# A change to a kernel

A Trainium2 kernel in raw Bass. Each change is traced through the code before it is run; then its result is given, and at the end why.

## The inputs

From the reference program:

~~~python
kernel_name = 'mk_adj_ffn_d1_adj_r2_2ec9cd'
~~~

The reference program's inputs, by name, type and shape:

~~~text
x: float32 [4096, 128]
adj: int32 [4096, 4096]
L0_gnn_inlayer2: float32 [4096, 128]
L0_gnn_W: float32 [128, 128]
L0_gnn_b: float32 [128]
L0_gnn_w1: float32 [128]
L0_gnn_b1: float32 [1]
L0_gnn_w2: float32 [128]
L0_gnn_b2: float32 [1]
L0_ffn_gate_w: float32 [128, 8]
L0_ffn_gate_b: float32 [8]
L0_ffn_W1: float32 [8, 128, 256]
L0_ffn_b1: float32 [8, 256]
L0_ffn_W2: float32 [8, 256, 128]
L0_ffn_b2: float32 [8, 128]
~~~

## The kernel

This version passes the check below. Parts that the changes do not touch are left out, as marked.

~~~python
from contextlib import ExitStack
import concourse.bass as bass
from concourse import mybir
P = 128
ALU = mybir.AluOpType
ACT = mybir.ActivationFunctionType
F32 = mybir.dt.float32
F16 = mybir.dt.float16
U8 = mybir.dt.uint8
U32 = mybir.dt.uint32
I32 = mybir.dt.int32
AX_X = mybir.AxisListType.X
# ... lines 13 to 16 left out
X_SCALE = 1024.0
W_SCALE = 256.0
C_SCALE = 64.0
def gnn_moe_kernel(nc, x, adj, in2, gnn_w, gnn_b, gnn_w1, gnn_b1, gnn_w2, gnn_b2,
                   gate_w, gate_b, W1, b1, W2, b2, out):
    N, D = x.shape
    E, _, H = W1.shape
    NK = N // P
    ST = 512
    NS = N // ST
    TS = ST // P
    Q = 4
    QJ = N // Q
    NB = QJ // P
    PR = 64
    NP = ST // PR
    PS_ = PR // 32
    SLOTS = 4
    CR = 4
    FC = H // P
    LAG = 3
    assert D == P and NS % 2 == 0 and E % 4 == 0 and FC == 2 and NP == 2 * SLOTS
    with ExitStack() as ctx:
        def sb(name, shape, dt=F32):
            return ctx.enter_context(nc.sbuf_tensor(name, shape, dt))
        def sem(name):
            return ctx.enter_context(nc.semaphore(name))
        bank = ctx.enter_context(nc.psum_tensor("bank", [P, 8, 512], F32))
        stage = sb("stage", [P, SLOTS, PS_, QJ], I32)
        maskT = sb("maskT", [P, 2, ST // 32, NB, 32, 4], U8)
        mask = sb("mask", [P, 2, PS_, QJ], U8)
        g_row = sb("g_row", [P, N])
        Y = sb("Y", [P, NK, D])
        x2 = sb("x2", [P, NK, D])
        share1 = sb("share1", [P, N])
# ... lines 52 to 54 left out
        w1h = sb("w1h", [P, E, H], F16)
        w1l = sb("w1l", [P, E, H], F16)
        w2h = sb("w2h", [P, E * FC, D], F16)
# ... lines 58 to 64 stand in the diff
        x_j = share3[:, :].rearrange("p (k d) -> p k d", d=D)
        w1raw = share3[:, 0:E * H].rearrange("p (e f) -> p e f", e=E)
        w2raw = share3[:, E * H:2 * E * H].rearrange("p (c d) -> p c d", d=D)
        ones = sb("ones", [P, P])
        ident = sb("ident", [P, P])
        ident16 = sb("ident16", [P, P], F16)
        back = sb("back", [P, D + 2])
        W_sb = sb("W_sb", [P, D])
        w_col = sb("w_col", [P, 2])
        b_col = sb("b_col", [P, 1])
        b_rep = sb("b_rep", [P, P])
        gb12 = sb("gb12", [P, 2])
        c12 = sb("c12", [P, 2])
        G = sb("G", [P, 2])
        g1_rep = sb("g1_rep", [P, P])
        f_sb = sb("f_sb", [P, NK, 2])
        nf2 = sb("nf2", [P, NK])
        part_max = sb("part_max", [P, 3])
        all_max = sb("all_max", [P, 3])
        tmp = sb("tmp", [P, 8])
        bias_g = sb("bias_g", [P, 1])
# ... lines 86 to 91 stand in the diff
        ru = sb("ru", [P, NK])
        st1 = sb("st1", [P, NK, 6])
        mv1 = sb("mv1", [P, NK, 2])
        sd1 = sb("sd1", [P, NK])
        rs1 = sb("rs1", [P, NK])
        all_rows = sb("all_rows", [P, D + 1])
        oT = sb("oT", [P, ST])
        fin = sb("fin", [P, TS, D + 1])
        empty = sb("empty", [P, TS])
        rinv = sb("rinv", [P, TS])
        st2 = sb("st2", [P, TS, 6])
        mv2 = sb("mv2", [P, TS, 2])
        sd2 = sb("sd2", [P, TS])
        rs2 = sb("rs2", [P, TS])
        xn2 = sb("xn2", [P, TS, D])
        xs = sb("xs", [P, TS, D])
        diff = sb("diff", [P, TS])
        gate_sb = sb("gate_sb", [P, E])
        gateb_sb = sb("gateb_sb", [P, E])
        order = sb("order", [P, E])
        b1_sb = sb("b1_sb", [E * FC, P])
        b1T = sb("b1T", [P, E * FC])
        b2_sb = sb("b2_sb", [2 * E, D])
        b2h = sb("b2h", [2 * E, D], F16)
        b2l = sb("b2l", [2 * E, D], F16)
        sel = sb("sel", [2 * E, E, P], F16)
        stage32 = stage[:].rearrange("p a b c -> p (a b c)").bitcast(F32)
        h = stage32[:, 0:2 * FC * ST].rearrange("p (r f t) -> p r f t", r=2, f=FC)
        hw = stage32[:, 2 * FC * ST:4 * FC * ST].rearrange("p (r f t) -> p r f t", r=2, f=FC)
        at32 = maskT[:].rearrange("p a b c d e -> p (a b c d e)").bitcast(F32)
# ... lines 122 to 139 stand in the diff
        w_in = sem("w_in")
        adj_in = [sem(f"adj_in{i}") for i in range(SLOTS)]
        pool_const = sem("pool_const")
        pool_step = sem("pool_step")
# ... lines 144 to 149 stand in the diff
        f_ready = sem("f_ready")
        f_copied = sem("f_copied")
        pmax_ready = sem("pmax_ready")
        amax_ready = sem("amax_ready")
        bias_ready = sem("bias_ready")
        f1row_ready = sem("f1row_ready")
        grow_ready = sem("grow_ready")
        ru_exp = sem("ru_exp")
# ... lines 158 to 166 stand in the diff
        dve_step = sem("dve_step")
        conv_done = sem("conv_done")
        turned = sem("turned")
        c_ready = sem("c_ready")
        c_used = sem("c_used")
        oT_copied = sem("oT_copied")
        n_ready = sem("n_ready")
        post_step = sem("post_step")
        mv2_ready = sem("mv2_ready")
# ... lines 176 to 185 stand in the diff
        cwt_ready = sem("cwt_ready")
        cwt_copied = sem("cwt_copied")
        h_ready = sem("h_ready")
        gelu_done = sem("gelu_done")
        web_ready = sem("web_ready")
        hw_done = sem("hw_done")
# ... lines 192 to 198 left out
        def need(eng, s, v):
            if not (isinstance(v, int) and v <= 0):
                eng.wait_ge(s, v)
        def by_chunk(t):
            return t.rearrange("(q b a e) d -> q a b e d", q=Q, b=NB, a=32, e=4)
# ... lines 204 to 215 stand in the diff
                need(sp, conv_done, s * NP + p - SLOTS + 1)
                for q in range(Q):
# ... lines 218 to 228 stand in the diff
                sp.wait_ge(out_added, st + 1)
                sp.dma_start(out_v[st], out_sb).then_inc(out_free, 16)
            sp.wait_ge(out_free, 16 * NS + 1)
        @block.gpsimd
        def _(pool):
            pool.memset(ident[:], 0.0).then_inc(pool_step, 1)
            pool.memset(sel[:], 0.0).then_inc(pool_step, 1)
# ... lines 236 to 238 left out
            pool.wait_ge(pool_step, 2)
            pool.affine_select(out=ident[:], in_=ident[:], compare_op=ALU.not_equal, fill=1.0, base=0,
                               pattern=[[-1, P]], channel_multiplier=1).then_inc(pool_step, 1)
            pool.affine_select(out=sel[:], in_=sel[:], compare_op=ALU.not_equal, fill=1.0, base=0,
                               pattern=[[-1, E], [0, P]], channel_multiplier=1).then_inc(pool_step, 1)
            pool.wait_ge(pool_step, 4)
            pool.affine_select(out=sel[:], in_=sel[:], compare_op=ALU.not_equal, fill=1.0, base=-E,
                               pattern=[[-1, E], [0, P]], channel_multiplier=1).then_inc(pool_step, 1)
# ... lines 247 to 249 left out
            pool.tensor_copy(back[:, D:D + 1], ident[:, D - 1:D]).then_inc(pool_step, 1)
            pool.wait_ge(pool_step, 6)
# ... lines 252 to 271 stand in the diff
                     (w_col[:, 1:2], gnn_w2.rearrange("(p a) -> p a", a=1)),
                     (b_col[:], gnn_b.rearrange("(p a) -> p a", a=1)),
                     (gb12[:, 0:1], gnn_b1.rearrange("(p a) -> p a", a=1).partition_broadcast(P)),
                     (gb12[:, 1:2], gnn_b2.rearrange("(p a) -> p a", a=1).partition_broadcast(P)),
# ... lines 276 to 291 stand in the diff
            act.activation(u_col[:], f_sb[:, :, 1], ACT.Exp, bias=bias_u[:]).then_inc(ru_exp, 1)
# ... lines 293 to 311 stand in the diff
            def post_b(s):
# ... lines 313 to 345 stand in the diff
                    if f == 0:
                        need(act, hw_done, j - 1)
                    act.activation(h[:, e % 2, f], bank[:, 2 * (e % 2) + f, :], ACT.Gelu,
                                   bias=b1T[:, FC * e + f:FC * e + f + 1],
                                   scale=1.0 / (X_SCALE * W_SCALE)).then_inc(gelu_done, 1)
            def high(j, e):
                act.wait_ge(hw_done, j + 1)
                need(act, ffn2_done, j + 1 - HR)
                act.activation(hh[:, e % HR], hw[:, e % 2], ACT.Copy).then_inc(hh_done, 1)
            def copy_y(st):
                act.wait_ge(ffn2_done, (st + 1) * E)
# ... lines 357 to 368 stand in the diff
            copy_y(NS - 1)
        @block.vector
        def _(dve):
            steps = [0, 0]
            def link(ins):
                steps[0] += 1
                ins.then_inc(dve_step, 1)
                dve.wait_ge(dve_step, steps[0])
            dve.memset(ones[:], 1.0)
# ... lines 378 to 407 stand in the diff
            link(tt(tmp[:, 0:1], c12[:, 0:1], c12[:, 1:2], ALU.add))
            tt(tmp[:, 1:2], tmp[:, 0:1], F2, ALU.add)
            link(tt(tmp[:, 2:3], F2, NF2, ALU.add))
            link(tt(tmp[:, 3:4], tmp[:, 1:2], F1, ALU.add))
            link(tt(tmp[:, 4:5], tmp[:, 3:4], tmp[:, 2:3], ALU.max))
            link(dve.tensor_scalar(tmp[:, 5:6], tmp[:, 4:5], STEEP, None, ALU.mult))
# ... lines 414 to 425 stand in the diff
            def turn(s, p, par):
# ... lines 427 to 432 stand in the diff
                def post_link(ins):
                    n[0] += 1
# ... lines 435 to 447 stand in the diff
                for t in range(TS):
                    xt = x2[:, bass.ds(s * TS + t, 1), :].rearrange("p a d -> p (a d)")
                    ins = dve.scalar_tensor_tensor(xs[:, t], fin[:, t, 0:D], rinv[:, t:t + 1], xt, ALU.mult, ALU.add)
# ... lines 451 to 457 stand in the diff
                link_(dve.tensor_tensor(mv2[:, :, 1], st2[:, :, 2], st2[:, :, 5], ALU.add))
                dve.tensor_scalar(mv2[:, :, 0], mv2[:, :, 0], 0.5, None, ALU.mult)
                link_(dve.scalar_tensor_tensor(diff[:], diff[:], 0.25, diff[:], ALU.mult, ALU.mult))
# ... lines 461 to 485 stand in the diff
                        dve.wait_ge(turned, (s + 1) * NP)
                    if first and k == 0:
                        dve.wait_ge(grow_ready, NB)
                    need(dve, c_used, s * NK + k - CR + 1)
                    dve.scalar_tensor_tensor(
                        c[:, k % CR].rearrange("p (s i) -> p s i", i=32),
                        g_row[:, bass.ds(s * ST, ST)].rearrange("p (s i) -> p s i", i=32), r_col[:, k:k + 1],
# ... lines 493 to 549 stand in the diff
                need(dve, ffn2_done, j + 1 - HR)
                dve.tensor_tensor(hl[:, e % HR], hw[:, e % 2], hh[:, e % HR], ALU.subtract).then_inc(hl_done, 1)
# ... lines 552 to 558 stand in the diff
                    weigh(st * E + e, e)
                    if e or not first:
# ... lines 561 to 566 stand in the diff
                experts(st)
            low(NS * E - 1, E - 1)
            add_out(NS - 1)
        @block.tensor
# ... lines 571 to 642 stand in the diff
                    dst = bank[:, 2 * (e % 2) + f, :]
# ... lines 644 to 650 stand in the diff
                    need(pe, y_copied, st)
                pe.wait_ge(hl_done, j + 1)
                for f in range(FC):
# ... lines 654 to 656 left out
                    ins = mm(dst, wl, hh[:, r, f], start=False, stop=(e == E - 1 and f == FC - 1))
                ins.then_inc(ffn2_done, 1)
                if e == 0:
                    cols = bass.ds(st * ST, ST)
                    mm(dst, b2h[:], cwT[:, cols], start=False, stop=False)
                    mm(dst, b2l[:], cwT[:, cols], start=False, stop=False)
# ... lines 663 to 669 stand in the diff
                    ffn1(st * E + e, e, st)
                    if e >= LAG:
                        ffn2(st * E + e - LAG, e - LAG, st)
                    elif not first:
# ... lines 674 to 679 stand in the diff
            for e in range(E - LAG, E):
                ffn2((NS - 1) * E + e, e, NS - 1)
# ... lines 682 to 698 left out
~~~

## The check

Each version is built for the chip and then run in the instruction-level simulator with its race detector on. The run must end, and the outputs must be finite and agree with the reference within bounds. A version can fail by a data race, a semaphore race, a deadlock, NaN or inf, wrong values, a read of memory that it has not written, or a refusal by the build. The simulator fills memory that was never written with NaN and refuses most reads of bytes that still belong to an earlier tile.

## Change 1, to the kernel above

~~~diff
--- before.py
+++ after.py
@@ -58,7 +58,6 @@
         w2l = sb("w2l", [P, E * FC, D], F16)
         in2_j = share1[:, :].rearrange("p (k d) -> p k d", d=D)
         xin = in2_j
-        xnT = share1[:, :]
         in2T = share2[:, :]
         xh = share2[:, 0:N // 2].bitcast(F16)
         xl = share2[:, N // 2:N].bitcast(F16)
@@ -86,6 +85,9 @@
         bias_r = sb("bias_r", [P, 1])
         bias_u = sb("bias_u", [P, 1])
         eps = sb("eps", [P, 1])
+        nmr = sb("nmr", [P, TS])
+        gate_h = sb("gate_h", [P, E], F16)
+        gate_l = sb("gate_l", [P, E], F16)
         sig_bias = sb("sig_bias", [P, 1])
         r_col = sb("r_col", [P, NK])
         u_col = sb("u_col", [P, NK])
@@ -122,18 +124,19 @@
         HR = 4
         hh = at32[:, 0:HR * FC * ST // 2].bitcast(F16).rearrange("p (r f t) -> p r f t", r=HR, f=FC)
         hl = at32[:, HR * FC * ST // 2:HR * FC * ST].bitcast(F16).rearrange("p (r f t) -> p r f t", r=HR, f=FC)
-        gr = g_row[:, :]
+        gr = share1[:, :]
         lg = gr[:, 0:256].rearrange("p (n e) -> p n e", e=E)
         pr = gr[:, 256:512].rearrange("p (n e) -> p n e", e=E)
         code = gr[:, 512:768].rearrange("p (n e) -> p n e", e=E)
         sel1 = gr[:, 768:1024].rearrange("p (n e) -> p n e", e=E)
         sel2 = gr[:, 1024:1280].rearrange("p (n e) -> p n e", e=E)
         rowv = gr[:, 1280:1280 + 4 * NK].rearrange("p (v n) -> p v n", v=4)
-        cwT = gr[0:2 * E, 1536:1536 + N // 2].bitcast(F16)
-        cw16 = gr[:, 3584:3584 + NK * E].bitcast(F16).rearrange("p (n e) -> p n e", e=2 * E)
+        cwT = gr[0:2 * E, 1664:1664 + N // 2].bitcast(F16)
+        cw16 = gr[:, 1408:1408 + NK * E].bitcast(F16).rearrange("p (n e) -> p n e", e=2 * E)
         y_sb = c[:, 0, :]
         out_sb = c[:, 1, :].rearrange("p (t d) -> p t d", d=D)
         small_in = sem("small_in")
+        late_in = sem("late_in")
         in2_in = sem("in2_in")
         xj_in = sem("xj_in")
         xn_in = sem("xn_in")
@@ -144,6 +147,8 @@
         dve_const = sem("dve_const")
         brep_done = sem("brep_done")
         gc_done = sem("gc_done")
+        gate_split = sem("gate_split")
+        b2_split = sem("b2_split")
         g_copied = sem("g_copied")
         in2t_ready = sem("in2t_ready")
         in2t_copied = sem("in2t_copied")
@@ -158,9 +163,13 @@
         mv1_ready = sem("mv1_ready")
         sd1_ready = sem("sd1_ready")
         rs1_ready = sem("rs1_ready")
+        xc_step = sem("xc_step")
+        xc_done = sem("xc_done")
+        xin_made = sem("xin_made")
         xin_sum = sem("xin_sum")
         S_ready = sem("S_ready")
         y_rows = sem("y_rows")
+        w_step = sem("w_step")
         wsplit = sem("wsplit")
         b1_ready = sem("b1_ready")
         b1_copied = sem("b1_copied")
@@ -176,10 +185,15 @@
         sd2_ready = sem("sd2_ready")
         xn2_ready = sem("xn2_ready")
         xt_ready = sem("xt_ready")
-        xt_copied = sem("xt_copied")
+        x2_kept = sem("x2_kept")
+        nmr_ready = sem("nmr_ready")
+        lgp_ready = sem("lgp_ready")
+        lg_kept = sem("lg_kept")
         xh_ready = sem("xh_ready")
         xl_ready = sem("xl_ready")
-        lg_ready = sem("lg_ready")
+        z_ready = sem("z_ready")
+        rz_ready = sem("rz_ready")
+        route_step = sem("route_step")
         lgd_ready = sem("lgd_ready")
         pr_ready = sem("pr_ready")
         cw_ready = sem("cw_ready")
@@ -204,12 +218,18 @@
         adj_v = adj.rearrange("(t s i) (q j) -> t q i s j", s=PS_, i=32, q=Q)
         out_v = out.rearrange("(n t p) d -> n p t d", t=TS, p=P)
         dst_k = lambda t, q: t[32 * q:32 * q + 32].rearrange("a (b e) d -> a b (e d)", e=4)
-        NSMALL = 13
+        sums = bank[:, 5:8:2, :].rearrange("p b (t c) -> p b t c", c=256)
+        TURN = (2, 6)
+        ROUTE = ((0, NK - 2 * TS, 0), (NK - 2 * TS, NK, 1))
+        BA = (0, 2, 3)
         block = ctx.enter_context(nc.Block())
         @block.sync
         def _(sp):
-            for q in range(Q):
-                sp.dma_start(dst_k(in2_j, q), by_chunk(in2)[q].rearrange("a b e d -> a b (e d)")).then_inc(in2_in, 16)
+            half = NB // 2
+            for b in (0, half):
+                for q in range(Q):
+                    sp.dma_start(dst_k(in2_j, q)[:, b:b + half],
+                                 by_chunk(in2)[q].rearrange("a b e d -> a b (e d)")[:, b:b + half]).then_inc(in2_in, 16)
             for q in range(Q):
                 sp.dma_start(dst_k(x_j, q), by_chunk(x)[q].rearrange("a b e d -> a b (e d)")).then_inc(xj_in, 16)
             def load_adj(s, p):
@@ -218,11 +238,14 @@
                     sp.dma_start(stage[32 * q:32 * q + 32, p % SLOTS], adj_v[s * NP + p, q]).then_inc(adj_in[p % SLOTS], 16)
             for p in range(NP):
                 load_adj(0, p)
+            sp.dma_start(x2[:], x.rearrange("(n p) d -> p n d", p=P)).then_inc(xn_in, 16)
+            for p in range(NP):
+                load_adj(1, p)
             sp.wait_ge(y_rows, 1)
-            sp.wait_ge(xin_sum, 1)
+            sp.wait_ge(xin_made, 1)
             sp.dma_start(w1raw, W1.rearrange("e d f -> d e f")).then_inc(w_in, 16)
             sp.dma_start(w2raw, W2.rearrange("e (c f) d -> f (e c) d", c=FC)).then_inc(w_in, 16)
-            with sp.Fori(1, NS) as s:
+            with sp.Fori(2, NS) as s:
                 for p in range(NP):
                     load_adj(s, p)
             with sp.Fori(0, NS) as st:
@@ -252,20 +275,24 @@
             pool.drain().then_inc(pool_const, 1)
             pool.wait_ge(pmax_ready, 1)
             pool.partition_all_reduce(all_max[:], part_max[:], P, RMAX).then_inc(amax_ready, 1)
-            pool.wait_ge(rs1_ready, 1)
+            pool.wait_ge(xc_done, 1)
             pool.wait_ge(in2t_ready, NK // 4)
-            for k in range(NK):
-                ins = pool.tensor_scalar(xin[:, k], x_j[:, k], mv1[:, k, 0:1], rs1[:, k:k + 1],
-                                         ALU.subtract, ALU.mult)
-            ins.then_inc(pool_step, 1)
-            pool.wait_ge(pool_step, 7)
-            n, steps = NK // 2, 7
+            pool.tensor_tensor(xin, x_j, rs1[:].unsqueeze(2).to_broadcast([P, NK, D]), ALU.mult).then_inc(xin_made, 1)
+            pool.wait_ge(xin_made, 1)
+            n, steps = NK // 2, 6
             while n:
                 pool.tensor_tensor(xin[:, 0:n], xin[:, 0:n], xin[:, n:2 * n], ALU.add).then_inc(pool_step, 1)
                 steps += 1
                 pool.wait_ge(pool_step, steps)
                 n //= 2
             pool.drain().then_inc(xin_sum, 1)
+            pool.wait_ge(w_in, 32)
+            for n, (raw, hi, lo) in enumerate(((w1raw, w1h[:], w1l[:]), (w2raw, w2h[:], w2l[:]))):
+                pool.tensor_scalar(raw, raw, W_SCALE, None, ALU.mult).then_inc(w_step, 1)
+                pool.wait_ge(w_step, 2 * n + 1)
+                pool.tensor_copy(hi, raw).then_inc(w_step, 1)
+                pool.wait_ge(w_step, 2 * n + 2)
+                pool.tensor_tensor(lo, raw, hi, ALU.subtract).then_inc(wsplit, 1)
         @block.scalar
         def _(act):
             small = [(W_sb[:], gnn_w), (w_col[:, 0:1], gnn_w1.rearrange("(p a) -> p a", a=1)),
@@ -276,16 +303,22 @@
                      (gate_sb[:], gate_w), (gateb_sb[:], gate_b.rearrange("(a e) -> a e", a=1).partition_broadcast(P)),
                      (b1_sb[:], b1.rearrange("e (c f) -> (e c) f", c=FC)),
                      (b2_sb[0:E], b2), (b2_sb[E:2 * E], b2)]
-            for dst, src in small:
+            for n, (dst, src) in enumerate(small):
                 if len(src.shape) == 3:
                     src = src.rearrange("p a e -> p (a e)")
-                act.dma_start(dst, src).then_inc(small_in, 16)
-            act.dma_start(x2[:], x.rearrange("(n p) d -> p n d", p=P)).then_inc(xn_in, 16)
+                act.dma_start(dst, src).then_inc(small_in if n < 4 else late_in, 16)
+            def convert(s, p):
+                act.wait_ge(adj_in[p % SLOTS], 64 * (s * 2 + p // SLOTS + 1))
+                need(act, turned, s * NP + p - 1)
+                act.activation(mask[:, p % 2], stage[:, p % SLOTS], ACT.Sigmoid, bias=sig_bias[:],
+                               scale=1000.0).then_inc(conv_done, 1)
             for b in range(NB):
                 act.wait_ge(in2t_ready, b + 1)
-                act.activation(in2T[:, 512 * b:512 * b + 512], bank[:, 6 + b % 2, :], ACT.Copy).then_inc(in2t_copied, 1)
+                act.activation(in2T[:, 512 * b:512 * b + 512], bank[:, TURN[b % 2], :], ACT.Copy).then_inc(in2t_copied, 1)
+            act.wait_ge(dve_const, 1)
+            convert(0, 0)
+            convert(0, 1)
             act.wait_ge(mv1_ready, 1)
-            act.wait_ge(dve_const, 1)
             act.activation(sd1[:], mv1[:, :, 1], ACT.Sqrt, bias=eps[:]).then_inc(sd1_ready, 1)
             act.wait_ge(bias_ready, 1)
             act.activation(r_col[:], f_sb[:, :, 1], ACT.Exp, bias=bias_r[:], scale=-STEEP).then_inc(ru_exp, 1)
@@ -293,19 +326,10 @@
             g_nat = g_row[:, :].rearrange("p (q b a e) -> p b q a e", q=Q, b=NB, a=32, e=4)
             for b in range(NB):
                 act.wait_ge(f1row_ready, b + 1)
-                act.activation(g_nat[:, b], bank[:, 6 + b % 2, :].rearrange("p (e q a) -> p q a e", e=4, q=Q),
+                act.activation(g_nat[:, b], bank[:, TURN[b % 2], :].rearrange("p (e q a) -> p q a e", e=4, q=Q),
                                ACT.Exp, bias=bias_g[:], scale=STEEP).then_inc(grow_ready, 1)
             act.wait_ge(b1_ready, 1)
-            act.activation(b1T[:], bank[:, 4, 0:E * FC], ACT.Copy).then_inc(b1_copied, 1)
-            def convert(s, p):
-                act.wait_ge(adj_in[p % SLOTS], 64 * (s * 2 + p // SLOTS + 1))
-                need(act, turned, s * NP + p - 1)
-                act.activation(mask[:, p % 2], stage[:, p % SLOTS], ACT.Sigmoid, bias=sig_bias[:],
-                               scale=1000.0).then_inc(conv_done, 1)
-            def copy_oT(s):
-                act.wait_ge(c_used, (s + 1) * NK)
-                need(act, n_ready, s)
-                return act
+            act.activation(b1T[:], bank[:, 3, 0:E * FC], ACT.Copy).then_inc(b1_copied, 1)
             def post_a(s, par):
                 act.wait_ge(c_used, s * NK + NK)
                 act.activation(oT[:], bank[:, par, :], ACT.Copy).then_inc(oT_copied, 1)
@@ -313,33 +337,47 @@
                 act.wait_ge(mv2_ready, s + 1)
                 act.activation(sd2[:], mv2[:, :, 1], ACT.Sqrt, bias=eps[:]).then_inc(sd2_ready, 1)
             def post_c(s):
+                act.wait_ge(nmr_ready, s + 1)
+                for t in range(TS):
+                    ins = act.activation(xn2[:, t], xs[:, t], ACT.Identity, bias=nmr[:, t:t + 1], scale=rs2[:, t:t + 1])
+                ins.then_inc(xn2_ready, 1)
+                act.activation(x2[:, bass.ds(s * TS, TS), :], xs[:], ACT.Copy).then_inc(x2_kept, 1)
+            def post_d(s):
                 act.wait_ge(xt_ready, s + 1)
-                act.activation(xnT[:, bass.ds(s * ST, ST)], bank[:, 4, :], ACT.Copy).then_inc(xt_copied, 1)
+                act.activation(xh[:, bass.ds(s * ST, ST)], bank[:, 5, :], ACT.Copy, scale=X_SCALE).then_inc(xh_ready, 1)
+            def route_exp(n0, n1, r):
+                act.wait_ge(lgd_ready, r + 1)
+                act.activation(pr[:, n0:n1], lg[:, n0:n1], ACT.Exp).then_inc(pr_ready, 1)
+            def route_copy(n0, n1, r):
+                for n in range(n0, n1, 8):
+                    m = min(8, n1 - n)
+                    src = bank[0:2 * E, 7 if r else BA[n // 8], 0:m * P // 2].bitcast(F16)
+                    act.wait_ge(cwt_ready, n // 8 + 1)
+                    act.activation(cwT[:, P * n:P * (n + m)], src, ACT.Copy).then_inc(cwt_copied, 1)
             def supertile(s, par, first=False, last=False):
                 if not first:
                     post_a(s - 1, 1 - par)
                 for p in range(NP):
                     if not last:
                         convert(s + 1, p)
+                    if last and p == 0:
+                        route_exp(*ROUTE[0])
+                    if p == 2 and not first:
+                        post_b(s - 1)
                     if p == 3 and not first:
-                        post_b(s - 1)
-                    if p == 6 and not first:
                         post_c(s - 1)
-            for p in range(NP):
+                    if p == 5 and not first:
+                        post_d(s - 1)
+            act.wait_ge(conv_done, 5)
+            for p in range(5, NP):
                 convert(0, p)
             supertile(0, 0, first=True)
             with act.Fori(0, NS // 2 - 1) as i:
                 supertile(i * 2 + 1, 1)
                 supertile(i * 2 + 2, 0)
             supertile(NS - 1, 1, last=True)
+            route_copy(*ROUTE[0])
             post_a(NS - 1, 1)
-            post_b(NS - 1)
-            post_c(NS - 1)
-            act.wait_ge(lgd_ready, 1)
-            act.activation(pr, lg, ACT.Exp).then_inc(pr_ready, 1)
-            for n in range(4):
-                act.wait_ge(cwt_ready, n + 1)
-                act.activation(cwT[:, 1024 * n:1024 * n + 1024], bank[0:2 * E, n, :].bitcast(F16), ACT.Copy).then_inc(cwt_copied, 1)
             def gelu(j, e):
                 for f in range(FC):
                     act.wait_ge(h_ready, FC * j + f + 1)
@@ -357,12 +395,20 @@
                 act.activation(y_sb, bank[:, 6, :], ACT.Copy, scale=1.0 / (C_SCALE * W_SCALE)).then_inc(y_copied, 1)
             def experts(st, first=False):
                 for e in range(E):
+                    if e == LAG and not first:
+                        copy_y(st - 1)
                     gelu(st * E + e, e)
                     if e or not first:
                         high(st * E + e - 1, (e - 1) % E)
-                    if e == LAG and not first:
-                        copy_y(st - 1)
+                    if first and e == 2:
+                        post_b(NS - 1)
+                        post_c(NS - 1)
+                    if first and e == 4:
+                        post_d(NS - 1)
+                    if first and e == 6:
+                        route_exp(*ROUTE[1])
             experts(0, first=True)
+            route_copy(*ROUTE[1])
             with act.Fori(1, NS) as st:
                 experts(st)
             high(NS * E - 1, E - 1)
@@ -378,30 +424,30 @@
             dve.memset(sig_bias[:], -500.0)
             link(dve.memset(eps[:], LN_EPS))
             dve.drain().then_inc(dve_const, 1)
-            dve.wait_ge(small_in, 16 * 11)
+            dve.wait_ge(small_in, 64)
             dve.tensor_scalar(b_rep[:], ones[:], b_col[:], None, ALU.mult).then_inc(brep_done, 1)
+            dve.wait_ge(gc_done, 1)
+            dve.wait_ge(late_in, 16 * 7)
+            link(dve.tensor_copy(G[:], bank[:, 4, 0:2]))
+            dve.tensor_tensor(c12[:], bank[:, 4, 2:4], gb12[:], ALU.add)
+            link(dve.tensor_scalar(g1_rep[:], ones[:], G[:, 0:1], None, ALU.mult))
+            dve.drain().then_inc(g_copied, 1)
             dve.wait_ge(xj_in, 64)
-            for k in range(NK):
+            for k in range(NK // 2):
+                dve.bn_stats(st1[:, k], x_j[:, k])
+            dve.wait_ge(f_ready, 1)
+            dve.tensor_copy(f_sb[:], bank[:, 4, 0:2 * NK].rearrange("p (k c) -> p k c", c=2)).then_inc(f_copied, 1)
+            dve.wait_ge(f_copied, 1)
+            link(dve.tensor_scalar(nf2[:], f_sb[:, :, 1], -1.0, None, ALU.mult))
+            dve.tensor_reduce(part_max[:, 0:1], f_sb[:, :, 0], AX_X, ALU.max)
+            dve.tensor_reduce(part_max[:, 1:2], f_sb[:, :, 1], AX_X, ALU.max)
+            dve.tensor_reduce(part_max[:, 2:3], nf2[:], AX_X, ALU.max).then_inc(pmax_ready, 1)
+            for k in range(NK // 2, NK):
                 ins = dve.bn_stats(st1[:, k], x_j[:, k])
             link(ins)
             for k in range(NK):
                 ins = dve.bn_aggr(mv1[:, k], st1[:, k])
             ins.then_inc(mv1_ready, 1)
-            dve.wait_ge(gc_done, 1)
-            link(dve.tensor_copy(G[:], bank[:, 5, 0:2]))
-            dve.tensor_tensor(c12[:], bank[:, 5, 2:4], gb12[:], ALU.add)
-            link(dve.tensor_scalar(g1_rep[:], ones[:], G[:, 0:1], None, ALU.mult))
-            dve.drain().then_inc(g_copied, 1)
-            dve.wait_ge(sd1_ready, 1)
-            dve.reciprocal(rs1[:], sd1[:]).then_inc(rs1_ready, 1)
-            dve.wait_ge(rs1_ready, 1)
-            dve.wait_ge(f_ready, 1)
-            dve.tensor_copy(f_sb[:], bank[:, 5, 0:2 * NK].rearrange("p (k c) -> p k c", c=2)).then_inc(f_copied, 1)
-            dve.wait_ge(f_copied, 1)
-            link(dve.tensor_scalar(nf2[:], f_sb[:, :, 1], -1.0, None, ALU.mult))
-            dve.tensor_reduce(part_max[:, 0:1], f_sb[:, :, 0], AX_X, ALU.max)
-            dve.tensor_reduce(part_max[:, 1:2], f_sb[:, :, 1], AX_X, ALU.max)
-            dve.tensor_reduce(part_max[:, 2:3], nf2[:], AX_X, ALU.max).then_inc(pmax_ready, 1)
             dve.wait_ge(amax_ready, 1)
             F1, F2, NF2 = all_max[:, 0:1], all_max[:, 1:2], all_max[:, 2:3]
             tt = lambda o, a, b, op: dve.tensor_tensor(o, a, b, op)
@@ -414,12 +460,6 @@
             dve.scalar_tensor_tensor(bias_g[:], tmp[:, 1:2], STEEP, tmp[:, 5:6], ALU.mult, ALU.subtract)
             dve.scalar_tensor_tensor(bias_r[:], F2, STEEP, tmp[:, 5:6], ALU.mult, ALU.subtract)
             dve.tensor_scalar(bias_u[:], F2, -1.0, None, ALU.mult).then_inc(bias_ready, 1)
-            dve.wait_ge(ru_exp, 2)
-            link(tt(ru[:], rs1[:], u_col[:], ALU.mult))
-            for k in range(NK):
-                ins = dve.tensor_scalar(Y[:, k], x_j[:, k], mv1[:, k, 0:1], ru[:, k:k + 1], ALU.subtract, ALU.mult)
-            link(ins)
-            dve.tensor_copy(Y[:, :, D - 1], u_col[:]).then_inc(y_rows, 1)
             at = maskT[:].rearrange("p r s b i e -> p r s b e i")
             at32v = maskT[:].rearrange("p r s b i e -> p r s (b i e)").bitcast(U32)
             mask32 = mask[:].rearrange("p r s j -> p r (s j)").bitcast(U32)
@@ -427,6 +467,30 @@
                 dve.wait_ge(conv_done, s * NP + p + 1)
                 dve.transpose(at32v[:, par, PS_ * p:PS_ * p + PS_, :].rearrange("p s w -> p (s w)"),
                               mask32[:, p % 2]).then_inc(turned, 1)
+            def convert(p):
+                dve.wait_ge(adj_in[p % SLOTS], 64 * (p // SLOTS + 1))
+                dve.wait_ge(turned, p - 1)
+                dve.wait_ge(conv_done, p)
+                dve.tensor_scalar(mask[:, p % 2], stage[:, p % SLOTS], 0.0, None, ALU.is_gt).then_inc(conv_done, 1)
+            wide = lambda t: t.unsqueeze(2).to_broadcast([P, NK, D])
+            turn(0, 0, 0)
+            turn(0, 1, 0)
+            convert(2)
+            turn(0, 2, 0)
+            dve.tensor_tensor(x_j, x_j, wide(mv1[:, :, 0]), ALU.subtract).then_inc(xc_step, 1)
+            dve.wait_ge(sd1_ready, 1)
+            link(dve.reciprocal(rs1[:], sd1[:]))
+            dve.wait_ge(xc_step, 1)
+            dve.drain().then_inc(xc_done, 1)
+            convert(3)
+            turn(0, 3, 0)
+            dve.wait_ge(ru_exp, 2)
+            link(dve.tensor_tensor(ru[:], rs1[:], u_col[:], ALU.mult))
+            link(dve.tensor_tensor(Y[:], x_j, wide(ru[:]), ALU.mult))
+            dve.tensor_copy(Y[:, :, D - 1], u_col[:]).then_inc(y_rows, 1)
+            convert(4)
+            for p in range(4, NP):
+                turn(0, p, 0)
             POST = 8
             def post_chain(s):
                 n = [0]
@@ -435,13 +499,13 @@
                     ins.then_inc(post_step, 1)
                     dve.wait_ge(post_step, s * POST + n[0])
                 return post_link
-            sums = bank[:, 2:4, :].rearrange("p b (t c) -> p (b t) c", c=256)
             def post_a(s):
                 link_ = post_chain(s)
                 dve.wait_ge(n_ready, s + 1)
-                link_(dve.tensor_scalar(empty[:], sums[:, :, D], 0.0, None, ALU.is_equal))
+                link_(dve.tensor_scalar(empty[:].rearrange("p (b t) -> p b t", b=2), sums[:, :, :, D], 0.0, None, ALU.is_equal))
                 for t in range(TS):
-                    ins = dve.scalar_tensor_tensor(fin[:, t], all_rows[:], empty[:, t:t + 1], sums[:, t, 0:D + 1],
+                    ins = dve.scalar_tensor_tensor(fin[:, t], all_rows[:], empty[:, t:t + 1],
+                                                   sums[:, t // 2, t % 2, 0:D + 1],
                                                    ALU.mult, ALU.add)
                 link_(ins)
                 link_(dve.reciprocal(rinv[:], fin[:, :, D]))
@@ -451,7 +515,6 @@
                 link_(ins)
                 for t in range(TS):
                     ins = dve.bn_stats(st2[:, t], xs[:, t])
-                dve.tensor_copy(x2[:, bass.ds(s * TS, TS), :], xs[:])
                 link_(ins)
                 dve.tensor_tensor(diff[:], st2[:, :, 1], st2[:, :, 4], ALU.subtract)
                 dve.tensor_tensor(mv2[:, :, 0], st2[:, :, 1], st2[:, :, 4], ALU.add)
@@ -461,25 +524,47 @@
                 dve.scalar_tensor_tensor(mv2[:, :, 1], mv2[:, :, 1], 1.0 / D, diff[:], ALU.mult,
                                          ALU.add).then_inc(mv2_ready, 1)
             def post_b(s):
+                link_ = post_chain(s)
                 dve.wait_ge(sd2_ready, s + 1)
                 dve.reciprocal(rs2[:], sd2[:]).then_inc(post_step, 1)
                 dve.wait_ge(post_step, s * POST + POST)
-                for t in range(TS):
-                    ins = dve.tensor_scalar(xn2[:, t], xs[:, t], mv2[:, t, 0:1], rs2[:, t:t + 1], ALU.subtract, ALU.mult)
-                ins.then_inc(xn2_ready, 1)
+                dve.scalar_tensor_tensor(nmr[:], mv2[:, :, 0], -1.0, rs2[:], ALU.mult, ALU.mult).then_inc(nmr_ready, 1)
             def post_c(s):
                 cols = bass.ds(s * ST, ST)
-                dve.wait_ge(xt_copied, s + 1)
-                dve.tensor_scalar(xh[:, cols], xnT[:, cols], X_SCALE, None, ALU.mult).then_inc(xh_ready, 1)
                 dve.wait_ge(xh_ready, s + 1)
-                dve.scalar_tensor_tensor(xl[:, cols], xnT[:, cols], X_SCALE, xh[:, cols], ALU.mult,
+                dve.scalar_tensor_tensor(xl[:, cols], bank[:, 5, :], X_SCALE, xh[:, cols], ALU.mult,
                                          ALU.subtract).then_inc(xl_ready, 1)
-            def split_weights():
-                dve.wait_ge(w_in, 32)
-                for raw, hi, lo in ((w1raw, w1h[:], w1l[:]), (w2raw, w2h[:], w2l[:]), (b2_sb[:], b2h[:], b2l[:])):
-                    link(dve.tensor_scalar(hi, raw, W_SCALE, None, ALU.mult))
-                    ins = dve.scalar_tensor_tensor(lo, raw, W_SCALE, hi, ALU.mult, ALU.subtract)
-                ins.then_inc(wsplit, 1)
+            def post_d(s):
+                dve.wait_ge(lgp_ready, s + 1)
+                dve.scalar_tensor_tensor(lg[:, bass.ds(s * TS, TS), :], bank[:, 7, 0:TS * E].rearrange("p (t e) -> p t e", e=E),
+                                         1.0 / (X_SCALE * W_SCALE), gateb_sb[:].unsqueeze(1).to_broadcast([P, TS, E]),
+                                         ALU.mult, ALU.add).then_inc(lg_kept, 1)
+            def route_a(n0, n1, r):
+                dve.wait_ge(lg_kept, NS - 2 * (1 - r))
+                L = lg[:, n0:n1, :]
+                link(dve.tensor_reduce(rowv[:, 0, n0:n1], L, AX_X, ALU.max))
+                tt(L, L, rowv[:, 0, n0:n1].unsqueeze(2).to_broadcast([P, n1 - n0, E]), ALU.subtract).then_inc(lgd_ready, 1)
+            def route_b(n0, n1, r):
+                L, Pr, code_, s1, s2 = (t[:, n0:n1, :] for t in (lg, pr, code, sel1, sel2))
+                row = lambda v: rowv[:, v, n0:n1]
+                tok = lambda v: row(v).unsqueeze(2).to_broadcast([P, n1 - n0, E])
+                dve.wait_ge(pr_ready, r + 1)
+                dve.tensor_reduce(row(1), Pr, AX_X, ALU.add)
+                link(dve.tensor_reduce(row(2), Pr, AX_X, ALU.max))
+                for chosen, t in ((s1, Pr), (s2, L)):
+                    link(tt(code_, t, tok(2), ALU.is_equal))
+                    link(tt(code_, code_, order[:].unsqueeze(1).to_broadcast([P, n1 - n0, E]), ALU.mult))
+                    link(dve.tensor_reduce(row(3), code_, AX_X, ALU.max))
+                    link(tt(chosen, code_, tok(3), ALU.is_equal))
+                    if chosen is s1:
+                        link(dve.scalar_tensor_tensor(L, s1, -2.0, Pr, ALU.mult, ALU.add))
+                        link(dve.tensor_reduce(row(2), L, AX_X, ALU.max))
+                link(tt(s1, s1, s2, ALU.add))
+                dve.reciprocal(row(0), row(1))
+                link(tt(Pr, Pr, s1, ALU.mult))
+                link(dve.scalar_tensor_tensor(Pr, Pr, C_SCALE, tok(0), ALU.mult, ALU.mult))
+                link(dve.tensor_copy(cw16[:, n0:n1, 0:E], Pr))
+                tt(cw16[:, n0:n1, E:2 * E], Pr, cw16[:, n0:n1, 0:E], ALU.subtract).then_inc(cw_ready, 1)
             def supertile(s, par, first=False, last=False):
                 for k in range(NK):
                     if k == 0:
@@ -493,57 +578,40 @@
                         at[:, par, :, k // 4, k % 4, :], ALU.max, ALU.mult).then_inc(c_ready, 1)
                     if k % 4 == 3 and not last:
                         turn(s + 1, k // 4, 1 - par)
-                    if not first and k == 12:
+                    if not first and k == 8:
                         post_a(s - 1)
-                    if not first and k == 20:
+                    if not first and k == 14:
                         post_b(s - 1)
-                    if not first and k == 29:
+                    if not first and k == 23:
                         post_c(s - 1)
+                    if not first and k == 30:
+                        post_d(s - 1)
                     if first and k == 16:
+                        dve.wait_ge(late_in, 16 * 7)
+                        link(dve.tensor_scalar(gate_h[:], gate_sb[:], W_SCALE, None, ALU.mult))
+                        dve.scalar_tensor_tensor(gate_l[:], gate_sb[:], W_SCALE, gate_h[:], ALU.mult,
+                                                 ALU.subtract).then_inc(gate_split, 1)
+                        link(dve.tensor_scalar(b2h[:], b2_sb[:], W_SCALE, None, ALU.mult))
+                        dve.scalar_tensor_tensor(b2l[:], b2_sb[:], W_SCALE, b2h[:], ALU.mult,
+                                                 ALU.subtract).then_inc(b2_split, 1)
+                    if last and k == 3:
+                        route_a(*ROUTE[0])
+                    if last and k == 11:
+                        route_b(*ROUTE[0])
+                    if first and k == NK - 1:
+                        dve.wait_ge(S_ready, 1)
                         dve.wait_ge(xn_in, 16)
-                        split_weights()
-                        dve.wait_ge(S_ready, 1)
-                        dve.tensor_copy(all_rows[:, 0:D], bank[:, 5, 0:D]).then_inc(dve_step, 1)
-                        steps[0] += 1
-            for p in range(NP):
-                turn(0, p, 0)
+                        link(dve.tensor_copy(all_rows[:, 0:D], bank[:, 3, 0:D]))
             supertile(0, 0, first=True)
-            dve.wait_ge(dve_step, steps[0])
             with dve.Fori(0, NS // 2 - 1) as i:
                 supertile(i * 2 + 1, 1)
                 supertile(i * 2 + 2, 0)
             supertile(NS - 1, 1, last=True)
-            post_a(NS - 1)
-            post_b(NS - 1)
-            post_c(NS - 1)
-            tok = lambda v: rowv[:, v, :].unsqueeze(2).to_broadcast([P, NK, E])
-            over = lambda t: t.unsqueeze(1).to_broadcast([P, NK, E])
-            dve.wait_ge(lg_ready, 1)
-            link(tt(lg, bank[:, 5, 0:NK * E].rearrange("p (n e) -> p n e", e=E), over(gateb_sb[:]), ALU.add))
-            link(dve.tensor_reduce(rowv[:, 0], lg, AX_X, ALU.max))
-            tt(lg, lg, tok(0), ALU.subtract).then_inc(lgd_ready, 1)
-            dve.wait_ge(pr_ready, 1)
-            dve.tensor_reduce(rowv[:, 1], pr, AX_X, ALU.add)
-            link(dve.tensor_reduce(rowv[:, 2], pr, AX_X, ALU.max))
-            for chosen in (sel1, sel2):
-                link(tt(code, pr if chosen is sel1 else lg, tok(2), ALU.is_equal))
-                link(tt(code, code, over(order[:]), ALU.mult))
-                link(dve.tensor_reduce(rowv[:, 3], code, AX_X, ALU.max))
-                link(tt(chosen, code, tok(3), ALU.is_equal))
-                if chosen is sel1:
-                    link(dve.scalar_tensor_tensor(lg, sel1, -2.0, pr, ALU.mult, ALU.add))
-                    link(dve.tensor_reduce(rowv[:, 2], lg, AX_X, ALU.max))
-            link(tt(sel1, sel1, sel2, ALU.add))
-            link(dve.reciprocal(rowv[:, 0], rowv[:, 1]))
-            link(tt(pr, pr, sel1, ALU.mult))
-            link(dve.scalar_tensor_tensor(pr, pr, C_SCALE, tok(0), ALU.mult, ALU.mult))
-            link(dve.tensor_copy(cw16[:, :, 0:E], pr))
-            tt(cw16[:, :, E:2 * E], pr, cw16[:, :, 0:E], ALU.subtract).then_inc(cw_ready, 1)
             def weigh(j, e):
                 dve.wait_ge(gelu_done, FC * (j + 1))
                 dve.wait_ge(web_ready, j + 1)
                 need(dve, hl_done, j - 1)
-                dve.tensor_tensor(hw[:, e % 2], h[:, e % 2], bank[:, 4 + e % 2, :].unsqueeze(1).to_broadcast([P, FC, ST]),
+                dve.tensor_tensor(hw[:, e % 2], h[:, e % 2], bank[:, 4, :].unsqueeze(1).to_broadcast([P, FC, ST]),
                                   ALU.mult).then_inc(hw_done, 1)
             def low(j, e):
                 dve.wait_ge(hh_done, j + 1)
@@ -552,7 +620,7 @@
             def add_out(st):
                 dve.wait_ge(yt_ready, st + 1)
                 dve.wait_ge(out_free, st * 16 + 1)
-                dve.tensor_tensor(out_sb, bank[:, 7, :].rearrange("p (t d) -> p t d", d=D),
+                dve.tensor_tensor(out_sb, bank[:, 5, :].rearrange("p (t d) -> p t d", d=D),
                                   x2[:, bass.ds(st * TS, TS), :], ALU.add).then_inc(out_added, 1)
             def experts(st, first=False):
                 for e in range(E):
@@ -561,6 +629,18 @@
                         low(st * E + e - 1, (e - 1) % E)
                     if e == LAG + 1 and not first:
                         add_out(st - 1)
+                    if first and e == 1:
+                        post_a(NS - 1)
+                    if first and e == 2:
+                        post_b(NS - 1)
+                    if first and e == 4:
+                        post_c(NS - 1)
+                    if first and e == 5:
+                        post_d(NS - 1)
+                    if first and e == 6:
+                        route_a(*ROUTE[1])
+                    if first and e == 7:
+                        route_b(*ROUTE[1])
             dve.memset(eps[:], LN_EPS).then_inc(out_free, 1)
             experts(0, first=True)
             with dve.Fori(1, NS) as st:
@@ -571,72 +651,80 @@
         def _(pe):
             mm = pe.matmul
             pe.wait_ge(brep_done, 1)
-            mm(bank[:, 5, 0:2], W_sb[:], w_col[:], start=True, stop=True)
-            mm(bank[:, 5, 2:4], b_rep[:], w_col[:], start=True, stop=True).then_inc(gc_done, 1)
+            mm(bank[:, 4, 0:2], W_sb[:], w_col[:], start=True, stop=True)
+            mm(bank[:, 4, 2:4], b_rep[:], w_col[:], start=True, stop=True).then_inc(gc_done, 1)
             pe.wait_ge(pool_const, 1)
-            pe.wait_ge(in2_in, 64)
             for b in range(NB):
+                pe.wait_ge(in2_in, 64 * (1 + b // (NB // 2)))
                 need(pe, in2t_copied, b - 1)
                 for e in range(4):
-                    ins = pe.transpose(bank[:, 6 + b % 2, P * e:P * e + P], in2_j[:, 4 * b + e], ident[:])
+                    ins = pe.transpose(bank[:, TURN[b % 2], P * e:P * e + P], in2_j[:, 4 * b + e], ident[:])
                 ins.then_inc(in2t_ready, 1)
-            pe.transpose(bank[:, 4, 0:E * FC], b1_sb[:], ident[0:E * FC, 0:E * FC]).then_inc(b1_ready, 1)
+            pe.wait_ge(late_in, 16 * 7)
+            pe.transpose(bank[:, 3, 0:E * FC], b1_sb[:], ident[0:E * FC, 0:E * FC]).then_inc(b1_ready, 1)
             pe.wait_ge(in2t_copied, NB)
             pe.wait_ge(g_copied, 1)
             for k in range(NK):
-                ins = mm(bank[:, 5, 2 * k:2 * k + 2], in2T[:, P * k:P * k + P], G[:], start=True, stop=True)
+                ins = mm(bank[:, 4, 2 * k:2 * k + 2], in2T[:, P * k:P * k + P], G[:], start=True, stop=True)
             ins.then_inc(f_ready, 1)
             for b in range(NB):
                 need(pe, grow_ready, b - 1)
-                mm(bank[:, 6 + b % 2, :], g1_rep[:], in2T[:, 512 * b:512 * b + 512], start=True, stop=True).then_inc(f1row_ready, 1)
-            sums = bank[:, 2:4, :].rearrange("p b (t c) -> p (b t) c", c=256)
+                mm(bank[:, TURN[b % 2], :], g1_rep[:], in2T[:, 512 * b:512 * b + 512], start=True, stop=True).then_inc(f1row_ready, 1)
             def post_a(s):
                 pe.wait_ge(oT_copied, s + 1)
                 for t in range(TS):
-                    ins = mm(sums[:, t, 0:D + 1], oT[:, P * t:P * t + P], back[:, 0:D + 1], start=True, stop=True)
+                    ins = mm(sums[:, t // 2, t % 2, 0:D + 1], oT[:, P * t:P * t + P], back[:, 0:D + 1], start=True, stop=True)
                 ins.then_inc(n_ready, 1)
             def post_b(s):
                 pe.wait_ge(xn2_ready, s + 1)
                 for t in range(TS):
-                    ins = pe.transpose(bank[:, 4, P * t:P * t + P], xn2[:, t], ident[:])
+                    ins = pe.transpose(bank[:, 5, P * t:P * t + P], xn2[:, t], ident[:])
                 ins.then_inc(xt_ready, 1)
-            def supertile(s, par, first=False):
+            def post_c(s):
+                pe.wait_ge(xl_ready, s + 1)
+                for t in range(TS):
+                    toks = bass.ds(s * ST + P * t, P)
+                    dst = bank[:, 7, E * t:E * t + E]
+                    mm(dst, xh[:, toks], gate_h[:], start=True, stop=False)
+                    mm(dst, xl[:, toks], gate_h[:], start=False, stop=False)
+                    ins = mm(dst, xh[:, toks], gate_l[:], start=False, stop=True)
+                ins.then_inc(lgp_ready, 1)
+            def route(n0, n1, r):
+                pe.wait_ge(cw_ready, r + 1)
+                for n in range(n0, n1, 8):
+                    m = min(8, n1 - n)
+                    dst = bank[0:2 * E, 7 if r else BA[n // 8], :].bitcast(F16)
+                    for t in range(m):
+                        ins = pe.transpose(dst[:, P * t:P * t + P], cw16[:, n + t], ident16[:])
+                    ins.then_inc(cwt_ready, 1)
+            def supertile(s, par, first=False, last=False):
                 for k in range(NK):
                     pe.wait_ge(c_ready, s * NK + k + 1)
                     mm(bank[:, par, :], Y[:, k], c[:, k % CR], start=(k == 0), stop=(k == NK - 1)).then_inc(c_used, 1)
-                    if first and k == 8:
+                    if first and k == NK - 3:
                         pe.wait_ge(xin_sum, 1)
-                        pe.wait_ge(f_copied, 1)
-                        mm(bank[:, 5, 0:D], ones[:], xin[:, 0], start=True, stop=True).then_inc(S_ready, 1)
-                    if not first and k == 6:
+                        pe.wait_ge(gate_split, 1)
+                        mm(bank[:, 3, 0:D], ones[:], xin[:, 0], start=True, stop=True).then_inc(S_ready, 1)
+                    if not first and k == 5:
                         post_a(s - 1)
-                    if not first and k == 26:
+                    if not first and k == 18:
                         post_b(s - 1)
+                    if not first and k == 25:
+                        post_c(s - 1)
+                    if last and k == 28:
+                        route(*ROUTE[0])
             pe.wait_ge(y_rows, 1)
             pe.wait_ge(b1_copied, 1)
             supertile(0, 0, first=True)
             with pe.Fori(0, NS // 2 - 1) as i:
                 supertile(i * 2 + 1, 1)
                 supertile(i * 2 + 2, 0)
-            supertile(NS - 1, 1)
-            post_a(NS - 1)
-            post_b(NS - 1)
-            pe.wait_ge(xt_copied, NS)
-            for n in range(NK):
-                ins = mm(bank[:, 5, E * n:E * n + E], xnT[:, P * n:P * n + P], gate_sb[:], start=True, stop=True)
-            ins.then_inc(lg_ready, 1)
-            pe.wait_ge(cw_ready, 1)
-            for n in range(4):
-                dst = bank[0:2 * E, n, :].bitcast(F16)
-                for t in range(8):
-                    ins = pe.transpose(dst[:, P * t:P * t + P], cw16[:, 8 * n + t], ident16[:])
-                ins.then_inc(cwt_ready, 1)
-            pe.wait_ge(cwt_copied, 4)
-            pe.wait_ge(xl_ready, NS)
-            pe.wait_ge(wsplit, 1)
+            supertile(NS - 1, 1, last=True)
+            pe.wait_ge(cwt_copied, len(BA))
+            pe.wait_ge(wsplit, 2)
+            pe.wait_ge(b2_split, 1)
             def ffn1(j, e, st):
                 cols = bass.ds(st * ST, ST)
-                need(pe, hw_done, j - 1)
                 need(pe, gelu_done, FC * (j - 1))
                 for f in range(FC):
                     wh, wl = w1h[:, e, P * f:P * f + P], w1l[:, e, P * f:P * f + P]
@@ -644,7 +732,9 @@
                     mm(dst, wh, xh[:, cols], start=True, stop=False)
                     mm(dst, wh, xl[:, cols], start=False, stop=False)
                     mm(dst, wl, xh[:, cols], start=False, stop=True).then_inc(h_ready, 1)
-                mm(bank[:, 4 + e % 2, :], sel[:, e], cwT[:, cols], start=True, stop=True).then_inc(web_ready, 1)
+            def spread(j, e, st):
+                need(pe, hw_done, j)
+                mm(bank[:, 4, :], sel[:, e], cwT[:, bass.ds(st * ST, ST)], start=True, stop=True).then_inc(web_ready, 1)
             def ffn2(j, e, st):
                 dst = bank[:, 6, :]
                 if e == 0:
@@ -663,7 +753,7 @@
             def turn_y(st):
                 pe.wait_ge(y_copied, st + 1)
                 for t in range(TS):
-                    ins = pe.transpose(bank[:, 7, P * t:P * t + P], y_sb[:, P * t:P * t + P], ident[:])
+                    ins = pe.transpose(bank[:, 5, P * t:P * t + P], y_sb[:, P * t:P * t + P], ident[:])
                 ins.then_inc(yt_ready, 1)
             def experts(st, first=False):
                 for e in range(E):
@@ -674,6 +764,16 @@
                         ffn2(st * E + e - LAG, e - LAG + E, st - 1)
                     if e == LAG and not first:
                         turn_y(st - 1)
+                    spread(st * E + e, e, st)
+                    if first and e == 0:
+                        post_a(NS - 1)
+                    if first and e == 3:
+                        post_b(NS - 1)
+                    if first and e == 4:
+                        post_c(NS - 1)
+                    if first and e == E - 1:
+                        route(*ROUTE[1])
+                        pe.wait_ge(cwt_copied, len(BA) + 1)
             experts(0, first=True)
             with pe.Fori(1, NS) as st:
                 experts(st)
~~~

### Trace

1. The hunks in order.
 - SBUF: `xnT` goes; `nmr`, `gate_h`, `gate_l` are added. `gr` moves from `g_row` to `share1`, and `cwT`, `cw16` get new offsets. New semaphores appear.
 - `sums` becomes banks 5 and 7; `TURN` = 2, 6; `ROUTE` and `BA` = 0, 2, 3 are added.
 - SP: in2 comes in two halves; x2 and adjacency s=1 load before the weights.
 - Pool: one multiply by `rs1`, the sum tree, then the weight split.
 - ACT: small DMAs split over `small_in`/`late_in`; early converts, `post_c`, `post_d`, `route_exp`, `route_copy`; the last post stages move into `experts(0)`.
 - DVE: reordered prologue, `convert` for p=2..4, new `post_*`, `route_a/b`.
 - PE: banks renumbered, gate logits per supertile, `route`, `spread`; the waits in front of `ffn1` are replaced.

2. `share1` layout with NK=32, E=8: lg 0..256, pr, code, sel1, sel2 up to 1280, rowv 1280..1408, cw16 1408..1664, cwT 1664..3712 of N=4096. No overlap. Does lg destroy xin? `post_d(0)` runs in supertile 1, and DVE waited `S_ready` at k=31 of supertile 0; PE waited `xin_sum` before that matmul. This is ordered.

3. DMA counts. The first four entries go to `small_in` (64) and the remaining seven to `late_in` (112). The waits `64` and `16 * 7` match the eleven entries.

4. `conv_done` now has two incrementing engines. ACT makes 1 and 2. DVE `convert(p)` waits `conv_done` >= p for p=2, 3, 4, giving 3, 4, 5. ACT waits 5 before p=5. Each increment follows the previous one, so the values stay unambiguous. `load_adj(1,0)` waits 8-4+1=5, which is p=4 out of slot 0. `load_adj(1,7)` waits 12, reached by `convert(1,3)`, which needs `turned` 10, the turn at k=7. PE needs only `y_rows` for that, and nothing there waits on weights. No cycle.

5. Pool steps. Constants end at 6; the tree starts from 6 and its first add waits 7. The xin multiply waits `xc_done`, which follows the centred x_j and `rs1`. The weight DMA over x_j waits `y_rows` and `xin_made`, both readers. DVE reads mv1 for the subtraction after several links on later DVE instructions; the Trainium skill states that VectorE's queue is strict FIFO and that the next operation starts after the pipe empties when it is held, and warns that adjacent unsynchronised reads can be stale. Here later links lie between, so completion is covered.

6. Steady post chain for s=0 in supertile 1. ACT copies bank 0, PE k=5 writes banks 5/7, DVE k=8 reads them, ACT p=2 does the sqrt, DVE k=14 makes nmr, ACT p=3 makes xn2, PE k=18 transposes into bank 5, ACT p=5 makes xh, DVE k=23 makes xl after `xh_ready`, PE k=25 writes bank 7 after `xl_ready`, DVE k=30 reads it after `lgp_ready`. Each wait is met by work issued earlier on its engine. `post_step`: seven links in `post_a` and the eighth in `post_b`, equal to `POST`.
 Is xs overwritten while ACT still reads it? DVE `post_a(1)` waits `n_ready` 2, from PE after `oT_copied` 2, issued on ACT after `post_c(0)`. Closed.

7. Operands. `xl` takes PSUM in one operand only; gate matmuls are fp16 with fp16 into bank 7; each t finishes its group before the next `start=True`, so clearing the bank's bits does no harm. Pool touches SBUF only. The transposes in `route` fill an even, packed run of fp16.

8. Last supertile, s=7, par=1. `route_a` at k=3 needs `lg_kept` 6, given at supertile 6, k=30. `route_exp` and `route_b` follow. PE at k=28 transposes 24 tiles into banks 0, 2, 3. Bank 0 was copied (`oT_copied` 7, waited at k=5), bank 3 was read by DVE in supertile 0, bank 2 by the grow at b=6. PE then runs k=29..31 into bank 1.

9. What follows on PE? `pe.wait_ge(cwt_copied, len(BA))` (3), `wsplit` 2, `b2_split` 1, then `experts(0, first=True)`, whose first call is `ffn1(0, 0, 0)`. In it `need(pe, gelu_done, FC * (j - 1))` has value -2 and emits nothing. `dst = bank[:, 2 * (e % 2) + f, :]` gives bank 0 for f=0 and bank 1 for f=1. Bank 1 holds the accumulated result of supertile 7.

10. Who reads bank 1, and is PE held until then? ACT issues `supertile(NS - 1, 1, last=True)`, then `route_copy(*ROUTE[0])`, then `post_a(NS - 1, 1)`, which waits `c_used` 256 and copies `bank[:, 1, :]` into oT, incrementing `oT_copied` to 8. The three `cwt_copied` increments come from the copies before that read, so reaching 3 says nothing about it. `wsplit` is Pool's and `b2_split` is DVE's, from supertile 0. PE waits `oT_copied` 8 only in `post_a(NS - 1)`, called after `spread` at e=0, hence after both halves of `ffn1`.
 In the old code PE ran `post_a(NS - 1)` before any `ffn1`, and that wait covered bank 1. The diff removed it from there.

11. Could another edge cover it? `spread` follows `ffn1`; ACT's `gelu` is ordered after `h_ready` but is a consumer. Bank 0's f=0 matmuls take only three 512-column passes. So the write with `start=True` into bank 1 and ACT's read of bank 1 overlap with no semaphore between them. The Trainium skill's PSUM page says a TensorE write and a ScalarE read of one bank and quadrant at once raise a collision, so the accesses need a guard.

12. Remaining tail. In `experts(0)`: DVE `post_a` at e=1 needs PE at e=0; PE `post_b` at e=3 needs ACT/DVE at e=2; PE `post_c` at e=4 needs `xl_ready` from DVE at e=4, whose `weigh(4)` needs `spread(4)`, issued before. PE's wait for `cwt_copied` 4 at e=7 comes after `ffn1(7)` and `spread(7)`, so ACT can finish gelu(7). No cycle.

13. Weighing: indices, counts and liveness close. The one open access is PE's `ffn1(0)` f=1 write to bank 1 against ACT's `post_a(7)` read. It is unordered on every schedule, so the race detector is expected to report a PSUM race between PE and ACT; failing that, oT would be corrupted.

Verdict before the run: it fails with a data race (chance of passing: 5 in 100).

### Result

The version failed with a semaphore race.

~~~text
SemaphoreRace: PE (I-2113) waits for semaphore $102 in2_in >= 64, which can be met by SP (I-52) (incremented it to 16), SP (I-53) (incremented it to 32), SP (I-54) (incremented it to 48), SP (I-55) (incremented it to 64) and also by SP (I-56) (incremented it to 80), SP (I-57) (incremented it to 96), SP (I-58) (incremented it to 112), SP (I-59) (incremented it to 128): on hardware the wait may pass after either.
~~~

## Trying a fix

PE's wait is `in2_in >= 64`. SP's I-52 to I-55 are the four DMAs of the lower half, raising it to 64; I-56 to I-59 are the upper half's, raising it to 128. SP issues all eight without a wait, so upper-half increments are ordered neither after PE's wait nor after the counted ones. The changed SP loop and `64 * (1 + b // (NB // 2))` set this off; the old wait took the whole count. Each half needs its own count of 64, which keeps the early start. `small_in`, `late_in` and `w_in` are waited at their totals. Separately, steps 10 and 11 hold: `ffn1(0, 0, 0)` can write bank 1 before ACT's `post_a(NS - 1, 1)` reads it. PE therefore also waits for `oT_copied` at `NS` before the experts.

~~~diff
--- before.py
+++ after.py
@@ -139,4 +139,5 @@
         late_in = sem("late_in")
         in2_in = sem("in2_in")
+        in2_late = sem("in2_late")
         xj_in = sem("xj_in")
         xn_in = sem("xn_in")
@@ -230,5 +231,5 @@
                 for q in range(Q):
                     sp.dma_start(dst_k(in2_j, q)[:, b:b + half],
-                                 by_chunk(in2)[q].rearrange("a b e d -> a b (e d)")[:, b:b + half]).then_inc(in2_in, 16)
+                                 by_chunk(in2)[q].rearrange("a b e d -> a b (e d)")[:, b:b + half]).then_inc(in2_in if b == 0 else in2_late, 16)
             for q in range(Q):
                 sp.dma_start(dst_k(x_j, q), by_chunk(x)[q].rearrange("a b e d -> a b (e d)")).then_inc(xj_in, 16)
@@ -656,5 +657,5 @@
             pe.wait_ge(pool_const, 1)
             for b in range(NB):
-                pe.wait_ge(in2_in, 64 * (1 + b // (NB // 2)))
+                pe.wait_ge(in2_in if b < NB // 2 else in2_late, 64)
                 need(pe, in2t_copied, b - 1)
                 for e in range(4):
@@ -722,4 +723,5 @@
             supertile(NS - 1, 1, last=True)
             pe.wait_ge(cwt_copied, len(BA))
+            pe.wait_ge(oT_copied, NS)
             pe.wait_ge(wsplit, 2)
             pe.wait_ge(b2_split, 1)
~~~

Each half now has four DMAs of 16 on its own semaphore, and each wait takes that semaphore's full 64. `oT_copied` reaches `NS` from ACT work that needs only `c_used`, which PE has already supplied, so the added wait closes no cycle. One semaphore more should fit. The main risk is another fault in the reordered prologue or the tail that the first message hid. Chance of passing: 77 in 100.

The patched version passed the check.

The run confirms that the patched version passes; it was not run on a chip. Separate counts cure the reported race. The `oT_copied` wait closes the bank 1 gap by the printed order, but no run tested it alone. It also holds the f=0 matmuls into bank 0, giving up their overlap with ACT's copy. The forecast's "needs only `c_used`" holds for the copy's own wait. `route_copy(*ROUTE[0])` stands before that copy and waits for `cwt_ready`, and PE's wait for `cwt_copied`, in front of the added one, has already seen it finish.

## Why change 1 failed

Where the counted increments are those of DMAs, an increment that a wait does not count is safe only when it is ordered after the wait or after the counted increments. The Trainium skill's DMA page gives the ground: engines finish independently, and DMAs in flight on one semaphore can fill each other's count. Before the change, four DMAs made up the whole 64.

A chip could be harmed: the transposes may read parts of `in2_j` that have not landed.

The trace in hindsight. No step examined `in2_in`. Step 1 noted "in2 comes in two halves", and step 3, on DMA counts, checked only `small_in` and `late_in`. Step 13 then said "indices, counts and liveness close", which is false: the count of `in2_in` was open.

The race in steps 9 to 11 is a likely second fault that the first run did not report, and no run showed it. Step 13 called it the one open access and predicted a data race, although the `in2_in` wait is met in the prologue and the run reported a semaphore race. The patched version orders that access with its wait for `oT_copied` at `NS`.

Step 4's "PE needs only `y_rows`" also passes over `pe.wait_ge(b1_copied, 1)` in front of `supertile(0, 0, first=True)`; that wait does not depend on `w_in`, so its finding of no cycle is unaffected.

To carry over. When one batch of DMAs is split so that a consumer may start on the first part, check that each part's wait takes the full total of its own semaphore, or that the later DMAs are ordered after that wait or after the increments it counts. Without either, a partial count on a shared semaphore does not say which DMAs landed.
